# A change to a kernel

A Trainium2 kernel in raw Bass. Each change is traced through the code before it is run; then its result is given, and at the end why.

## The inputs

From the reference program:

~~~python
kernel_name = 'mk_flamingo_gated_d1_seqx_r4_f2d1d1'
~~~

The reference program's inputs, by name, type and shape:

~~~text
x: float32 [8, 512, 256]
ctx_1024: float32 [8, 1024, 256]
mask_BxSxS2_if1: int32 [8, 512, 1024]
g_xattn: float32 [1]
g_ffn: float32 [1]
L0_xattn_Wq: float32 [256, 256]
L0_xattn_bq: float32 [256]
L0_xattn_Wk: float32 [256, 256]
L0_xattn_bk: float32 [256]
L0_xattn_Wv: float32 [256, 256]
L0_xattn_bv: float32 [256]
L0_xattn_Wo: float32 [256, 256]
L0_xattn_bo: float32 [256]
L0_ffn_gate_w: float32 [8, 256]
L0_ffn_wi_gate: float32 [8, 1024, 256]
L0_ffn_wi_up: float32 [8, 1024, 256]
L0_ffn_wo: float32 [8, 256, 1024]
~~~

## The kernel

This version passes the check below. Parts that the changes do not touch are left out, as marked.

~~~python
from contextlib import ExitStack
import concourse.bass as bass
from concourse import mybir
F32 = mybir.dt.float32
F32R = mybir.dt.float32r
BF16 = mybir.dt.bfloat16
I32 = mybir.dt.int32
U32 = mybir.dt.uint32
ALU = mybir.AluOpType
ACT = mybir.ActivationFunctionType
AX_X = mybir.AxisListType.X
P = 128
# ... lines 13 to 16 left out
class Plan:
    def __init__(self, B, S, S2, D, E, F, H=16, topk=32):
        self.B, self.S, self.S2, self.D, self.E, self.F, self.H = B, S, S2, D, E, F, H
# ... lines 20 to 32 left out
        self.TT = B * self.QT
# ... lines 34 to 42 left out
        self.CAP = max(int(N / E * 1.25), 1)
# ... lines 44 to 47 left out
def project(nc, pl, io, scr):
    QT, KB, KD, S, S2, D = pl.QT, pl.KB, pl.KD, pl.S, pl.S2, pl.D
    NH = S2 // 512
    with ExitStack() as ctx:
        sb = lambda name, shape, dt=F32: ctx.enter_context(nc.sbuf_tensor(name, shape, dt))
        psum = lambda name: ctx.enter_context(nc.psum_tensor(name, [P, 512], F32))
        sem = lambda name: ctx.enter_context(nc.semaphore(name))
# ... lines 55 to 59 left out
        xin = sb("p_xin", [P, 2, QT, D])
# ... lines 61 to 75 left out
        w_in = sem("p_w_in")
        x_in = [sem(f"p_x_in{u}") for u in range(2)]
# ... lines 78 to 97 left out
        def _(sp):
            for dst, src in ((wq, io["wqT"]), (wk, io["wkT"]), (wv, io["wvT"])):
                sp.dma_start(dst[:], src.rearrange("(k p) n -> p k n", p=P)).then_inc(w_in, 16)
            for dst, src in ((bq, io["bq"]), (bk, io["bk"])):
                sp.dma_start(dst[:], src).then_inc(w_in, 16)
            sp.dma_start(bv[:], io["bv"].partition_broadcast(P)).then_inc(w_in, 16)
# ... lines 104 to 123 left out
        def _(pool):
# ... lines 125 to 130 left out
            def load(n, u, first):
                if not first:
                    pool.wait_ge(xn_ready, n - 1)
                pool.dma_start(xin[:, u], io["x"][n].rearrange("(t p) d -> p t d", p=P)).then_inc(x_in[u], 16)
                if not first:
                    pool.wait_ge(a_full, (n - 1) * AF)
                pool.dma_start(ctxT[:, u], io["ctxT"][n].rearrange("(k p) s -> p k s", p=P)).then_inc(c_in[u], 16)
            over(pool, pl.B, 2, load)
        @block.tensor
        def _(pe):
            pe.wait_ge(w_in, 16 * 6)
# ... lines 142 to 179 left out
        def _(act):
            act.wait_ge(w_in, 16 * 6)
# ... lines 182 to 207 left out
        def _(dve):
            dve.wait_ge(w_in, 16 * 6)
            nc.vector.tensor_scalar(bqs[:], bq[:], float(pl.DK) ** -0.5, None, ALU.mult).then_inc(bqs_ready, 1)
            dve.wait_ge(const_ready, 2)
            def batch(n, u, first):
                done = [0]
                def link(ins):
                    done[0] += 1
                    ins.then_inc(own, 1)
                    dve.wait_ge(own, done[0])
                dve.wait_ge(x_in[u], 16 if first else (n - u) * 8 + 16)
                for t in range(QT):
                    ins = nc.vector.bn_stats(stats[:, u, t, :], xin[:, u, t, :])
# ... lines 221 to 224 left out
                nc.vector.tensor_scalar(veps[:, u], mv[:, u, :, 1], LN_EPS, None, ALU.add).then_inc(ln_stats, 1)
                for f in range(VF):
# ... lines 227 to 229 left out
                    nc.vector.tensor_tensor(
                        vp[:, u, 2 * f:2 * f + 2, :, 0:pl.DK],
                        ring_v[f % 4][:, :].rearrange("p (i h d) -> p i h d", i=2, h=pl.H),
                        bv[:].rearrange("p (h d) -> p h d", h=pl.H).unsqueeze(1).broadcast_to([P, 2, pl.H, pl.DK]),
                        ALU.add).then_inc(v_used, 1)
# ... lines 235 to 238 left out
                for t in range(QT):
                    ins = nc.vector.tensor_scalar(xn[:, u, t, :], xin[:, u, t, :], mv[:, u, t, 0:1], rstd[:, u, t:t + 1],
# ... lines 241 to 254 left out
def attend(nc, pl, io, scr, keep):
    G, TILES, KB, HG, DK, VW, KR, S, S2, QT = pl.G, pl.TILES, pl.KB, pl.HG, pl.DK, pl.VW, pl.KR, pl.S, pl.S2, pl.QT
# ... lines 257 to 265 left out
    assert pl.TT == pl.ITER and QT == 4 and PAIRS == QT and KB == 8
    with ExitStack() as ctx:
        sb = lambda name, shape, dt=F32: ctx.enter_context(nc.sbuf_tensor(name, shape, dt))
        psum = lambda name, cols=512: ctx.enter_context(nc.psum_tensor(name, [P, cols], F32))
        sem = lambda name: ctx.enter_context(nc.semaphore(name))
# ... lines 271 to 337 left out
        counted = sem("a_counted")
        summed = sem("a_summed")
# ... lines 340 to 348 left out
        def _(sp):
            mask_tiles = io["mask"].rearrange("b (t p) s -> (b t) p s", p=P)
# ... lines 351 to 369 left out
        def _(pe):
# ... lines 371 to 382 left out
            def mark(H, n):
# ... lines 384 to 391 left out
                for i in range(2):
                    k = 2 * n + i
                    keys = slice(k * P, (k + 1) * P)
# ... lines 395 to 401 left out
            def count(T):
                I, i = T // TILES, T % TILES
                if i == 0 and I:
                    pe.wait_ge(summed, I)
# ... lines 406 to 409 left out
                if i == TILES - 1:
                    mm.then_inc(counted, 1)
# ... lines 412 to 455 left out
        def _(act):
# ... lines 457 to 488 left out
            def sum_counts(I):
                act.wait_ge(counted, I + 1)
                if I:
                    act.wait_ge(summed, I)
                nc.scalar.activation(counts[:], ps_c[0:TILES, :], ACT.Copy, accum_out=lows[:, I:I + 1]).then_inc(summed, 1)
# ... lines 494 to 514 left out
        def _(dve):
# ... lines 516 to 550 left out
            def normalise(H):
                I, j = H // HG, H % HG
                dve.wait_ge(recip, H + 1)
                nc.vector.tensor_tensor(attn[:, I // G * QT:(I // G + 1) * QT, (I % G * HG + j) * DK:(I % G * HG + j + 1) * DK],
                                        ps_u[:, 0:QT * VW].rearrange("p (t c) -> p t c", c=VW)[:, :, 0:DK],
                                        rden[:, H % 2, :].unsqueeze(2).broadcast_to([P, QT, DK]), ALU.mult
# ... lines 557 to 585 left out
        def _(pool):
# ... lines 587 to 614 left out
            def step_under(T):
# ... lines 616 to 618 left out
                one = slice(T % 8, T % 8 + 1)
                nc.gpsimd.tensor_scalar(gap[:, one], last, 1.0 + 2.0 ** -23, -2.0 ** -124, ALU.mult, ALU.add
# ... lines 621 to 624 left out
            def sink(T):
# ... lines 626 to 630 left out
                nc.gpsimd.tensor_tensor(left[:, T % 2, :], src, g, ALU.add).then_inc(sunk, 1)
            def find_odd(I):
                m, v = top[:, I % 2], above[:, I % 2]
                last = m[:, :, pl.TOPK - 1:pl.TOPK]
                nc.gpsimd.tensor_tensor(v, last.broadcast_to([P, TILES, 2]), m[:, :, 7:16:8], ALU.subtract
# ... lines 636 to 639 left out
                nc.gpsimd.tensor_tensor(odd[:, I * TILES:(I + 1) * TILES], v[:, :, 0], v[:, :, 1], ALU.add
# ... lines 641 to 669 left out
def repair(nc, pl, io, scr, keep):
# ... lines 671 to 673 left out
    with ExitStack() as ctx:
        sb = lambda name, shape, dt=F32: ctx.enter_context(nc.sbuf_tensor(name, shape, dt))
        psum = lambda name, cols=512: ctx.enter_context(nc.psum_tensor(name, [P, cols], F32))
        sem = lambda name: ctx.enter_context(nc.semaphore(name))
        ones = sb("g_ones", [P, 1])
# ... lines 679 to 682 left out
        mask_bad = sb("g_mask_bad", [1, pl.TT])
# ... lines 684 to 748 left out
        def _(pool):
            nc.gpsimd.memset(ident[:], 0.0).then_inc(made, 1)
            nc.gpsimd.memset(ones[:], 1.0).then_inc(made, 1)
# ... lines 752 to 761 left out
        def _(sp):
            sp.dma_start(flat[:], lows[:]).then_inc(in_flat, 16)
            def tile(I, t, j):
# ... lines 765 to 773 left out
                sp.dma_start(mask[:], io["mask"].rearrange("b (t p) s -> (b t) p s", p=P)[(I // G) * QT + t]
# ... lines 775 to 777 left out
        def _(pe):
            pe.wait_ge(made, 3)
            nc.tensor.matmul(ps_t[0][0:1, 0:NT], ones[:], odd[:], start=True, stop=True).then_inc(sums_ready, 1)
            nc.tensor.matmul(ps_t[1][0:1, 0:pl.TT], ones[:], nonzero[:], start=True, stop=True).then_inc(sums_ready, 1)
# ... lines 782 to 817 left out
        def _(dve):
            V = nc.vector
            count = [0]
            def link(ins):
                count[0] += 1
                ins.then_inc(own, 1)
                dve.wait_ge(own, count[0])
            dve.wait_ge(sums_ready, 2)
            link(V.tensor_scalar(mask_bad[:], ps_t[1][0:1, 0:pl.TT], float(P * S2), None, ALU.not_equal))
# ... lines 827 to 830 left out
            for h, right in ((slice(0, half), P * (S2 - pl.TOPK)), (slice(half, QT), P * (S2 - 2 * pl.TOPK))):
                ins = V.tensor_scalar(of_tile[:, :, h], sums[:, :, h], float(right), None, ALU.not_equal)
            link(ins)
            link(V.scalar_tensor_tensor(out=bad[:], in0=ps_t[0][0:1, 0:NT], scalar=0.0, in1=bad[:], op0=ALU.is_gt,
                                        op1=ALU.max))
            by_mask = mask_bad[:].rearrange("p (b t) -> p b t", t=QT).unsqueeze(2).broadcast_to([1, pl.B, HG, QT])
            for g in range(G):
                part = bad[:].rearrange("p (b g j t) -> p b g j t", g=G, t=QT, j=HG)[:, :, g]
                ins = V.tensor_tensor(part, part, by_mask, ALU.max)
            link(ins)
            link(V.tensor_reduce(number[:], bad[:], AX_X, ALU.add))
            link(V.tensor_copy(total[:], number[:]))
            dve.wait_ge(made, 4)
            link(V.tensor_tensor(bad[:], bad[:], countdown[:], ALU.mult))
            n = dve.value_load(total[0:1, 0:1], min_val=0, max_val=NT)
            with dve.If(n > 0):
                with dve.Fori(0, (n + 7) // 8) as i:
                    dve.sem_clear(own)
                    count[0] = 0
                    link(V.max(eight[:], bad[:]))
                    link(V.match_replace(bad[:], eight[:], bad[:], -1.0))
                    link(V.tensor_scalar(flagged_tiles[:, bass.ds(i * 8 + 1, 8)], eight[:], -1.0, float(NT), ALU.mult, ALU.add))
            dve.sem_inc(free, 1)
            dve.sem_inc(v_free, 1)
            dve.sem_inc(again, 1)
            dve.sem_clear(own)
            dve.sem_inc(flags_ready, 1)
            def select(I, t, j, ahead=None):
                count[0] = 0
                take(dve, in_dve, 16)
                take(dve, cleared)
                take(dve, scored)
                link(V.copy_predicated(s[:], mask[:], ps_s[:]))
                dve.sem_inc(free, 1)
                link(V.max(top[:, 0:8], s[:]))
                V.tensor_scalar(nmax[:], top[:, 0:1], -1.0, None, ALU.mult).then_inc(topped, 1)
                for r in range(pl.ROUNDS):
                    if r:
                        link(V.max(top[:, 8 * r:8 * r + 8], work[:]))
                    if r == pl.ROUNDS - 1 and ahead is not None:
                        take_out()
                    link(V.match_replace(work[:], top[:, 8 * r:8 * r + 8], work[:] if r else s[:], TAKEN))
                if ahead is not None:
                    normalise(*ahead)
                take(dve, expd)
                dve.sem_inc(again, 1)
                V.scalar_tensor_tensor(out=ex[:], in0=work[:], scalar=TAKEN / 2, in1=ex[:], op0=ALU.is_lt, op1=ALU.mult
                                       ).then_inc(probs, 1)
                dve.sem_clear(own)
            def take_out():
                take(dve, out_ready)
                dve.sem_inc(v_free, 1)
                V.tensor_copy(outT[:], ps_o[0:VW, :]).then_inc(out_sb, 1)
            def normalise(I, t, j):
                take(dve, out_turned)
                link(V.reciprocal(rden[:], ps_u[:, DK:DK + 1]))
                link(V.tensor_scalar(attn[:, (I // G) * QT + t, bass.ds((I % G) * (HG * DK) + j * DK, DK)], ps_u[:, 0:DK], rden[:], None, ALU.mult))
            def step(tile, ahead):
                select(*tile, ahead)
            def finish(I, t, j):
                count[0] = 0
                take_out()
                normalise(I, t, j)
            flagged_in_turn(dve, select, step, finish)
def route(nc, pl, io, scr, out, keep):
    B, QT, TT, D, E, KD = pl.B, pl.QT, pl.TT, pl.D, pl.E, pl.KD
    CAP, K2 = pl.CAP, 2
    ROWS = E * K2 * CAP
    GB = 2
    GT = GB * QT
    NG = B // GB
    C = K2 * E
    attn, x1 = keep["attn"], keep["x1"]
    DX = pl.DX
    with ExitStack() as ctx:
        sb = lambda name, shape, dt=F32: ctx.enter_context(nc.sbuf_tensor(name, shape, dt))
        psum = lambda name, cols=512: ctx.enter_context(nc.psum_tensor(name, [P, cols], F32))
        sem = lambda name: ctx.enter_context(nc.semaphore(name))
        xn = sb("r_xn", [P, TT, DX])
        slot_to = sb("r_slot_to", [P, TT, 2], U32)
        wo = sb("r_wo", [P, KD, D])
        gate = sb("r_gate", [P, KD, E])
        bo = sb("r_bo", [P, D])
        g = sb("r_g", [P, 2])
        tg = sb("r_tg", [P, 2])
        ident = sb("r_ident", [P, P])
        upto = sb("r_upto", [P, P])
        ones = sb("r_ones", [P, P])
        lane = sb("r_lane", [P, E])
        xin = sb("r_xin", [P, 2, QT, D])
        aT = sb("r_aT", [P, QT, D])
        xT = sb("r_xT", [P, QT, D])
        stats = sb("r_stats", [P, 2, QT, 6])
        mv = sb("r_mv", [P, 2, QT, 2])
        veps = sb("r_veps", [P, 2, QT])
        std = sb("r_std", [P, 2, QT])
        rstd = sb("r_rstd", [P, 2, QT])
        aO = sb("r_aO", [P, D])
        order = sb("r_order", [P, 2, QT, 8])
        index = sb("r_index", [P, 2, QT, 8], U32)
        logit = sb("r_logit", [P, 2, QT, E])
        best = sb("r_best", [P, TT, 8])
# ... lines 933 to 939 stand in the diff
        first = sb("r_first", [P, TT, K2])
        tmp = sb("r_tmp", [P, TT, K2])
        gap = sb("r_gap", [P, TT])
        e2 = sb("r_e2", [P, TT])
        w1 = sb("r_w1", [P, TT])
        ps_a = [psum(f"r_ps_a{i}") for i in range(2)]
        ps_w = [psum(f"r_ps_w{i}") for i in range(2)]
        ps_x = [psum(f"r_ps_x{i}") for i in range(2)]
        ps_l = psum("r_ps_l")
        ps_n = psum("r_ps_n")
        w_in = sem("r_w_in")
        made = sem("r_made")
        x_in = [sem(f"r_x_in{u}") for u in range(2)]
        a_turned = sem("r_a_turned")
        a_sb = sem("r_a_sb")
        o_full = sem("r_o_full")
        x1_done = sem("r_x1_done")
        x1_kept = sem("r_x1_kept")
        var_done = sem("r_var_done")
        std_done = sem("r_std_done")
        xn_done = sem("r_xn_done")
        x_turned = sem("r_x_turned")
        x_sb = sem("r_x_sb")
        l_full = sem("r_l_full")
        l_sb = sem("r_l_sb")
# ... lines 965 to 971 stand in the diff
        picked = sem("r_picked")
        slots_done = sem("r_slots_done")
        sent = sem("r_sent")
        block = ctx.enter_context(nc.Block())
# ... lines 976 to 990 stand in the diff
            for b in (B - 2, B - 1):
                sp.wait_ge(x1_done, QT * (b + 1))
                keep_x1(b)
            sp.wait_ge(x1_kept, 16 * B)
        @block.gpsimd
        def _(pool):
            nc.gpsimd.memset(ident[:], 0.0).then_inc(made, 1)
            nc.gpsimd.memset(ones[:], 1.0).then_inc(made, 1)
            nc.gpsimd.iota(lane[:], pattern=[[1, E]], base=0, channel_multiplier=0,
                           allow_small_or_imprecise_dtypes=True).then_inc(made, 1)
            nc.gpsimd.iota(xn[:, :, DX - 1].bitcast(I32), pattern=[[P, TT]], base=0, channel_multiplier=1).then_inc(made, 1)
            nc.gpsimd.memset(xn[:, :, DX - 2:DX - 1], 0.0).then_inc(made, 1)
            pool.wait_ge(made, 5)
            nc.gpsimd.affine_select(out=ident[:], in_=ident[:], compare_op=ALU.not_equal, fill=1.0, base=0,
# ... lines 1005 to 1016 stand in the diff
                        pool.indirect_dma_start(
                            out=scr["disp"], out_offset=bass.IndirectOffsetOnAxis(ap=slot_to[:, t, k:k + 1], axis=0),
                            in_=xn[:, t, :], in_offset=None, bounds_check=ROWS - 1, oob_is_err=False).then_inc(sent, 16)
            pool.wait_ge(sent, 16 * TT * K2)
        @block.tensor
        def _(pe):
            pe.wait_ge(w_in, 16 * 5)
            pe.wait_ge(made, 7)
            def outputs(b, u, start):
                for t in range(QT):
                    i = t % 2
                    if i == 0 and not (start and b == 0):
                        pe.wait_ge(a_sb, 2 * b + t // 2 - 1)
                    for k in range(KD):
                        mm = nc.tensor.transpose(ps_a[t // 2][:, i * D + k * P:i * D + (k + 1) * P],
                                                 attn[:, b * QT + t, k * P:(k + 1) * P], ident[:])
                    if i == 1:
                        mm.then_inc(a_turned, 1)
                for t in range(QT):
                    i = t % 2
                    if i == 0:
                        pe.wait_ge(a_sb, 2 * b + t // 2 + 1)
                        if not (start and b == 0):
                            pe.wait_ge(x1_done, QT * (b - 1) + t + 2)
                    for k in range(KD):
                        mm = nc.tensor.matmul(ps_w[t // 2][:, i * D:(i + 1) * D], aT[:, t, k * P:(k + 1) * P], wo[:, k, :],
                                              start=(k == 0), stop=(k == KD - 1))
                    if i == 1:
                        mm.then_inc(o_full, 1)
            def logits(b, u, start):
                for t in range(QT):
                    i = t % 2
                    if i == 0:
                        pe.wait_ge(xn_done, b + 1)
                        if not start:
                            pe.wait_ge(x_sb, 2 * b + t // 2 - 1)
                    for k in range(KD):
                        mm = nc.tensor.transpose(ps_x[t // 2][:, i * D + k * P:i * D + (k + 1) * P],
                                                 xn[:, b * QT + t, k * P:(k + 1) * P], ident[:])
                    if i == 1:
                        mm.then_inc(x_turned, 1)
                if not start:
                    pe.wait_ge(l_sb, b)
                for t in range(QT):
                    pe.wait_ge(x_sb, 2 * b + t // 2 + 1)
                    for k in range(KD):
                        mm = nc.tensor.matmul(ps_l[:, t * E:(t + 1) * E], xT[:, t, k * P:(k + 1) * P], gate[:, k, :],
                                              start=(k == 0), stop=(k == KD - 1))
                mm.then_inc(l_full, 1)
            def step(b, u, start):
                outputs(b, u, start)
                if not (start and b == 0):
                    logits(b - 1, 1 - u, start and b == 1)
                if b and b % GB == 0:
# ... lines 1071 to 1084 stand in the diff
        @block.scalar
        def _(act):
            act.wait_ge(w_in, 16 * 5)
            nc.scalar.activation(tg[:], g[:], ACT.Tanh).then_inc(tanh_done, 1)
            def copies(b, u, start):
                for h in range(2):
                    act.wait_ge(a_turned, 2 * b + h + 1)
                    if not (start and b == 0):
                        act.wait_ge(o_full, 2 * b)
                    nc.scalar.copy(aT[:, 2 * h:2 * h + 2, :].rearrange("p t d -> p (t d)"), ps_a[h][:]).then_inc(a_sb, 1)
            def turned(b, u, start):
                for h in range(2):
                    act.wait_ge(x_turned, 2 * b + h + 1)
                    if not start:
                        act.wait_ge(l_full, b)
                    nc.scalar.copy(xT[:, 2 * h:2 * h + 2, :].rearrange("p t d -> p (t d)"), ps_x[h][:]).then_inc(x_sb, 1)
            def step(b, u, start):
                copies(b, u, start)
                if not (start and b == 0):
                    turned(b - 1, 1 - u, start and b == 1)
                act.wait_ge(var_done, b + 1)
                nc.scalar.activation(std[:, u], veps[:, u], ACT.Sqrt).then_inc(std_done, 1)
                if b and b % GB == 0:
                    odds(b // GB - 1)
            def odds(g):
                n = slice(g * GT, (g + 1) * GT)
                act.wait_ge(e_in, g + 1)
                nc.scalar.activation(e2[:, n], gap[:, n], ACT.Exp).then_inc(e_out, 1)
            over(act, B, 2, step)
            turned(B - 1, 1, False)
            odds(NG - 1)
        @block.vector
        def _(dve):
            count = [0]
            def link(ins):
                count[0] += 1
                ins.then_inc(own, 1)
                dve.wait_ge(own, count[0])
            def residual(b, u, start):
                for t in range(QT):
                    if t % 2 == 0:
                        dve.wait_ge(o_full, 2 * b + t // 2 + 1)
                    link(nc.vector.tensor_tensor(aO[:], ps_w[t // 2][:, t % 2 * D:(t % 2 + 1) * D], bo[:], ALU.add))
                    link(nc.vector.scalar_tensor_tensor(out=x1[:, b * QT + t, :], in0=aO[:], scalar=tg[:, 0:1],
                                                        in1=xin[:, u, t, :], op0=ALU.mult, op1=ALU.add))
                for t in range(QT):
                    ins = nc.vector.bn_stats(stats[:, u, t, :], x1[:, b * QT + t, :])
                link(ins)
                nc.vector.bn_aggr(mv[:, u, 0, :], stats[:, u, 0, :]).then_inc(x1_done, QT)
                for t in range(1, QT):
                    ins = nc.vector.bn_aggr(mv[:, u, t, :], stats[:, u, t, :])
                link(ins)
                nc.vector.tensor_scalar(veps[:, u], mv[:, u, :, 1], LN_EPS, None, ALU.add).then_inc(var_done, 1)
            def choose(b, u, start):
                dve.wait_ge(l_full, b + 1)
                link(nc.vector.tensor_copy(logit[:, u], ps_l[:, 0:QT * E].rearrange("p (t e) -> p t e", e=E)))
                nc.vector.max(order[:, u, 0, :], logit[:, u, 0, :]).then_inc(l_sb, 1)
                for t in range(1, QT):
                    ins = nc.vector.max(order[:, u, t, :], logit[:, u, t, :])
                link(ins)
                for t in range(QT):
                    ins = nc.vector.max_index(index[:, u, t, :], order[:, u, t, :], logit[:, u, t, :])
                link(ins)
                nc.vector.tensor_copy(best[:, bass.ds(b * QT, QT), :], order[:, u])
                link(nc.vector.tensor_copy(which[:, bass.ds(b * QT, QT), :], index[:, u]))
            def norm(b, u, start):
                dve.wait_ge(std_done, b + 1)
                link(nc.vector.reciprocal(rstd[:, u], std[:, u]))
                for t in range(QT):
                    ins = nc.vector.tensor_scalar(xn[:, b * QT + t, 0:D], x1[:, b * QT + t, :], mv[:, u, t, 0:1],
                                                  rstd[:, u, t:t + 1], ALU.subtract, ALU.mult)
                ins.then_inc(xn_done, 1)
            def step(b, u, start):
                if not (start and b == 0):
                    dve.wait_ge(own, count[0])
                    nc.vector.sem_clear(own)
                count[0] = 0
                dve.wait_ge(x_in[u], 16 if start else (b - u) * 8 + 16)
                residual(b, u, start)
                if not (start and b == 0):
                    choose(b - 1, 1 - u, start and b == 1)
                if b and b % GB == 0:
                    mark(b // GB - 1)
                norm(b, u, start)
                if b and b % GB == 0:
                    slots(b // GB - 1)
            def mark(g):
                n = slice(g * GT, (g + 1) * GT)
                nc.vector.tensor_tensor(gap[:, n], best[:, n, 1], best[:, n, 0], ALU.subtract).then_inc(e_in, 1)
                link(nc.vector.tensor_copy(chosen[:, n], which[:, n, 0:K2]))
                for k in range(K2):
                    ins = nc.vector.tensor_tensor(onehot[:, n, k, :], lane[:].unsqueeze(1).broadcast_to([P, GT, E]),
                                                  chosen[:, n, k:k + 1].broadcast_to([P, GT, E]), ALU.is_equal)
                ins.then_inc(hot, 1)
            def slots(g):
                V = nc.vector
                n = slice(g * GT, (g + 1) * GT)
                flat = lambda ap: ap.rearrange("p t k e -> p (t k e)")
# ... lines 1183 to 1188 stand in the diff
                link(V.tensor_reduce(at[:, n], place[:], AX_X, ALU.add))
                link(V.tensor_scalar(valid[:, n], at[:, n], float(CAP), None, ALU.is_le))
                link(V.scalar_tensor_tensor(out=tmp[:, n], in0=at[:, n], scalar=-1.0, in1=valid[:, n], op0=ALU.add,
                                            op1=ALU.mult))
                link(V.tensor_tensor(first[:, n], first[:, n], tmp[:, n], ALU.add))
                link(V.tensor_scalar(tmp[:, n], valid[:, n], -float(1 << 20), float(1 << 20), ALU.mult, ALU.add))
                dve.wait_ge(e_out, g + 1)
                link(V.tensor_scalar(w1[:, n], e2[:, n], 1.0, None, ALU.add))
                link(V.reciprocal(w1[:, n], w1[:, n]))
                link(V.tensor_scalar(w1[:, n], w1[:, n], tg[:, 1:2], None, ALU.mult))
                V.tensor_copy(xn[:, n, D], w1[:, n])
                V.tensor_tensor(xn[:, n, D + 1], w1[:, n], e2[:, n], ALU.mult)
                link(V.tensor_tensor(tmp[:, n], tmp[:, n], first[:, n], ALU.add))
                V.tensor_copy(slot_to[:, n], tmp[:, n]).then_inc(slots_done, 1)
            dve.wait_ge(w_in, 16 * 5)
            dve.wait_ge(tanh_done, 1)
            dve.wait_ge(made, 3)
            over(dve, B, 2, step)
            nc.vector.sem_clear(own)
            count[0] = 0
            choose(B - 1, 1, False)
            V = nc.vector
            mark(NG - 1)
            slots(NG - 1)
def experts(nc, pl, io, scr, out):
    D, E, F, KD, CAP = pl.D, pl.E, pl.F, pl.KD, pl.CAP
    FB = F // P
    RT = 2 if (2 * CAP) % (2 * P) == 0 else 1
    R = RT * P
    NCH = 2 * CAP // R
    DX, XB = pl.DX, 4
    PIECES = 4
    PART = KD * F // PIECES
    assert CAP % P == 0 and FB >= PIECES + 2
    with ExitStack() as ctx:
        sb = lambda name, shape, dt=F32: ctx.enter_context(nc.sbuf_tensor(name, shape, dt))
        psum = lambda name, cols=512: ctx.enter_context(nc.psum_tensor(name, [P, cols], F32))
        sem = lambda name: ctx.enter_context(nc.semaphore(name))
        ident = sb("e_ident", [P, P])
        raw = sb("e_raw", [P, 2, KD * F])
        wh, wl = (sb(n, [P, 2, 3, KD * F], F32R) for n in ("e_wh", "e_wl"))
        assert KD * F == FB * D
        xin = sb("e_xin", [P, XB, RT, DX])
        xh, xl = (sb(n, [P, 2, KD, R], F32R) for n in ("e_xh", "e_xl"))
        th = sb("e_th", [P, 2, R])
        sg = sb("e_sg", [P, 2, R])
        h = sb("e_h", [P, 2, R])
        hh, hl = (sb(n, [P, 2, FB, R], F32R) for n in ("e_hh", "e_hl"))
        y = sb("e_y", [P, 2, RT, D])
        ps_x = psum("e_ps_x")
        ps_gu = [psum(f"e_ps_gu{i}") for i in range(4)]
        ps_y = [psum(f"e_ps_y{i}") for i in range(2)]
        id0 = sem("e_id0")
        ident_ready = sem("e_ident_ready")
        raw_in = [sem(f"e_raw_in{u}") for u in range(2)]
        x_in = [sem(f"e_x_in{u}") for u in range(XB)]
        x_turned = sem("e_x_turned")
        x_high = sem("e_x_high")
        x_cut = sem("e_x_cut")
        w_high = sem("e_w_high")
        w_cut = sem("e_w_cut")
        gu_full = sem("e_gu_full")
        th_done = sem("e_th_done")
        sg_done = sem("e_sg_done")
        h_done = sem("e_h_done")
        h_high = sem("e_h_high")
        h_cut = sem("e_h_cut")
        y_full = sem("e_y_full")
        y_sb = sem("e_y_sb")
        added = sem("e_added")
        block = ctx.enter_context(nc.Block())
        @block.gpsimd
        def _(pool):
            nc.gpsimd.memset(ident[:], 0.0).then_inc(id0, 1)
            pool.wait_ge(id0, 1)
            nc.gpsimd.affine_select(out=ident[:], in_=ident[:], compare_op=ALU.not_equal, fill=1.0, base=0,
                                    pattern=[[-1, P]], channel_multiplier=1).then_inc(ident_ready, 1)
            def add_rows(C):
                pool.wait_ge(y_sb, RT * (C + 1))
                if C:
                    pool.wait_ge(added, 16 * RT * C)
                for r in range(RT):
                    pool.indirect_dma_start(
                        out=out.rearrange("b s d -> (b s) d"),
                        out_offset=bass.IndirectOffsetOnAxis(ap=xin[:, C % XB, r, DX - 1:DX].bitcast(U32), axis=0),
                        in_=y[:, C % 2, r, :], in_offset=None, bounds_check=pl.N - 1, oob_is_err=False,
                        compute_op=ALU.add).then_inc(added, 16)
            for C in range(E * NCH):
                add_rows(C)
            pool.wait_ge(added, 16 * RT * E * NCH)
        @block.sync
        def _(sp):
            def load_weight(e, n):
# ... lines 1282 to 1284 left out
                sp.dma_start(raw[:, (u + n) % 2, :].rearrange("p (k f) -> p k f", k=FB if n == 2 else KD),
                             io[name][e].rearrange("(k p) f -> p k f", p=P)).then_inc(raw_in[(u + n) % 2], 16)
            def load_rows(C):
                if C >= XB:
                    sp.wait_ge(added, 16 * RT * (C - XB + 1))
                sp.dma_start(xin[:, C % XB], scr["disp_c"][C].rearrange("(r p) d -> p r d", p=P)).then_inc(x_in[C % XB], 16)
# ... lines 1291 to 1294 left out
            for C in range(E * NCH):
# ... lines 1296 to 1298 left out
                if e + 1 < E and c == 0:
                    load_weight(e + 1, 0)
                    load_weight(e + 1, 1)
                if e + 1 < E and c == NCH - 1:
                    load_weight(e + 1, 2)
        @block.tensor
        def _(pe):
            pe.wait_ge(ident_ready, 1)
            def turn(C, first):
                pe.wait_ge(x_in[C % XB], 16 * (C // XB + 1))
                if not first:
                    pe.wait_ge(x_cut, C)
                for k in range(KD):
                    for r in range(RT):
                        mm = nc.tensor.transpose(ps_x[:, k * R + r * P:k * R + (r + 1) * P],
                                                 xin[:, C % XB, r, k * P:(k + 1) * P], ident[:])
# ... lines 1315 to 1322 left out
            def up(C, s, u, start):
                pe.wait_ge(x_cut, C + 1)
                for f in range(FB):
# ... lines 1326 to 1328 left out
                    for i in range(2):
                        part = [slice(k * F + f * P, k * F + (f + 1) * P) for k in range(KD)]
# ... lines 1331 to 1334 left out
            def down(C, s, u, start):
# ... lines 1336 to 1338 left out
                for r in range(RT):
                    rows = slice(r * P, (r + 1) * P)
# ... lines 1341 to 1353 left out
            over(pe, E, 2, expert)
            for q in (2 * NCH - 2, 2 * NCH - 1):
                down((E - 2) * NCH + q, q % 2, 1, False)
        @block.scalar
        def _(act):
# ... lines 1359 to 1374 left out
            def weigh(C):
                act.wait_ge(y_full, C + 1)
                if C >= 2:
                    act.wait_ge(added, 16 * RT * (C - 1))
                for r in range(RT):
                    k = (C % NCH * RT + r) * P // CAP
                    nc.scalar.activation(y[:, C % 2, r, :], ps_y[C % 2][:, r * D:(r + 1) * D], ACT.Identity,
                                         scale=xin[:, C % XB, r, D + k:D + k + 1]).then_inc(y_sb, 1)
            over(act, E, 2, expert)
            for C in (E * NCH - 2, E * NCH - 1):
                weigh(C)
        @block.vector
        def _(dve):
# ... lines 1388 to 1403 left out
            def cut_weight(e, u, n, i):
                part = slice(i * PART, (i + 1) * PART)
# ... lines 1406 to 1409 left out
            def expert(e, u, start, last=False):
                for c in range(NCH):
# ... lines 1412 to 1417 left out
                    for f in range(FB):
# ... lines 1419 to 1422 left out
                        nc.vector.scalar_tensor_tensor(out=sg[:, f % 2, :], in0=th[:, f % 2, :], scalar=1.0,
                                                       in1=ps_gu[f % 4][:, 0:R], op0=ALU.add, op1=ALU.mult).then_inc(sg_done, 1)
# ... lines 1425 to 1446 left out
            with dve.Fori(1, E // 2 - 1) as r:
                expert(2 * r + 1, 1, False)
                expert(2 * r + 2, 0, False)
            expert(E - 1, 1, False, last=True)
def build(nc, io, out):
    B, S, D = io["x"].shape
    S2 = io["ctxT"].shape[2]
    E, _, F = io["wgT"].shape
    pl = Plan(B, S, S2, D, E, F)
    dram = lambda name, shape, dt=F32: nc.dram_tensor(name, shape, dt, kind="Internal").ap()
    scr = {
# ... lines 1458 to 1460 left out
        "disp": dram("scr_disp", (E * 2 * pl.CAP, pl.DX)),
    }
    project(nc, pl, io, scr)
# ... lines 1464 to 1466 left out
    with ExitStack() as ctx:
        sb = lambda name, shape, dt=F32: ctx.enter_context(nc.sbuf_tensor(name, shape, dt))
        keep = {}
        with ExitStack() as inner:
            keep["attn"] = inner.enter_context(nc.sbuf_tensor("attn", [P, pl.TT, D], F32))
# ... lines 1472 to 1474 left out
            keep["nonzero"] = inner.enter_context(nc.sbuf_tensor("nonzero", [P, pl.TT], F32))
            flat = scr["disp"].rearrange("r d -> (r d)")
            scr["disp_z"] = flat.rearrange("(i p n) -> i p n", i=pl.ITER // 2, p=P)
            attend(nc, pl, io, scr, keep)
            repair(nc, pl, io, scr, keep)
            route(nc, pl, io, scr, out, keep)
        R = 2 * P if (2 * pl.CAP) % (2 * P) == 0 else P
        scr["disp_c"] = scr["disp"].rearrange("(c r) d -> c r d", r=R)
        experts(nc, pl, io, scr, out)
def lay_out(inputs):
# ... lines 1485 to 1487 left out
    D = a["x"].shape[2]
# ... lines 1489 to 1491 left out
    return {
# ... lines 1493 to 1504 left out
        "bo": c(a["L0_xattn_bo"]),
# ... lines 1506 to 1510 left out
def kernel(**inputs):
# ... lines 1512 to 1516 left out
    arrays, io = {}, {}
    for name, a in lay_out(inputs).items():
        arrays[f"in_{name}"] = a
        io[name] = nc.dram_tensor(f"in_{name}", a.shape, _mybir.dt.from_np(a.dtype), kind="ExternalInput").ap()
    shape = _np.asarray(inputs["x"]).shape
    out = nc.dram_tensor("out_0", shape, F32, kind="ExternalOutput").ap()
    build(nc, io, out)
    r = _run(nc, [arrays], core_ids=[0])
    return r.results[0]["out_0"]
~~~

## The check

Each version is built for the chip and then run in the instruction-level simulator with its race detector on. The run must end, and the outputs must be finite and agree with the reference within bounds. A version can fail by a data race, a semaphore race, a deadlock, NaN or inf, wrong values, a read of memory that it has not written, or a refusal by the build. The simulator fills memory that was never written with NaN and refuses most reads of bytes that still belong to an earlier tile.

## Change 1, to the kernel above

~~~diff
--- before.py
+++ after.py
@@ -933,7 +933,8 @@
         which = sb("r_which", [P, TT, 8], U32)
         chosen = sb("r_chosen", [P, TT, K2])
         onehot = sb("r_onehot", [P, TT, K2, E])
-        sofar = sb("r_sofar", [P, TT + 1, K2, E])
+        here = sb("r_here", [P, NG, C])
+        sofar = sb("r_sofar", [P, NG, C])
         place = sb("r_place", [P, GT, K2, E])
         at = sb("r_at", [P, TT, K2])
         valid = sb("r_valid", [P, TT, K2])
@@ -965,7 +966,7 @@
         tanh_done = sem("r_tanh_done")
         own = sem("r_own")
         hot = sem("r_hot")
-        added = sem("r_added")
+        summed = sem("r_summed")
         counted = sem("r_counted")
         e_in = sem("r_e_in")
         e_out = sem("r_e_out")
@@ -976,15 +977,17 @@
         @block.sync
         def _(sp):
             sp.dma_start(wo[:], io["woT"].rearrange("(k p) n -> p k n", p=P)).then_inc(w_in, 16)
+            sp.dma_start(xin[:, 0], io["x"][0].rearrange("(t p) d -> p t d", p=P)).then_inc(x_in[0], 16)
+            sp.dma_start(bo[:], io["bo"].partition_broadcast(P)).then_inc(w_in, 16)
             sp.dma_start(gate[:], io["gateT"].rearrange("(k p) n -> p k n", p=P)).then_inc(w_in, 16)
-            sp.dma_start(bo[:], io["bo"].partition_broadcast(P)).then_inc(w_in, 16)
             for i, name in enumerate(("g_xattn", "g_ffn")):
                 sp.dma_start(g[:, i:i + 1], io[name][0].partition_broadcast(P)).then_inc(w_in, 16)
             def load(b, u, start):
                 if not start:
                     sp.wait_ge(x1_done, QT * (b - 1))
                     keep_x1(b - 2)
-                sp.dma_start(xin[:, u], io["x"][b].rearrange("(t p) d -> p t d", p=P)).then_inc(x_in[u], 16)
+                if b:
+                    sp.dma_start(xin[:, u], io["x"][b].rearrange("(t p) d -> p t d", p=P)).then_inc(x_in[u], 16)
             def keep_x1(b):
                 sp.dma_start(out[b].rearrange("(t p) d -> p t d", p=P), x1[:, bass.ds(b * QT, QT), :]).then_inc(x1_kept, 16)
             over(sp, B, 2, load)
@@ -1005,12 +1008,8 @@
                                     pattern=[[-1, P]], channel_multiplier=1).then_inc(made, 1)
             nc.gpsimd.affine_select(out=upto[:], in_=ones[:], compare_op=ALU.is_ge, fill=0.0, base=0,
                                     pattern=[[1, P]], channel_multiplier=-1).then_inc(made, 1)
-            nc.gpsimd.memset(sofar[:, 0], 0.0).then_inc(added, 1)
+            nc.gpsimd.memset(sofar[:, 0], 0.0).then_inc(summed, 1)
             for g in range(NG):
-                pool.wait_ge(hot, g + 1)
-                for t in range(g * GT, (g + 1) * GT):
-                    pool.wait_ge(added, t + 1)
-                    nc.gpsimd.tensor_tensor(sofar[:, t + 1], sofar[:, t], onehot[:, t], ALU.add).then_inc(added, 1)
                 pool.wait_ge(slots_done, g + 1)
                 for t in range(g * GT, (g + 1) * GT):
                     for k in range(K2):
@@ -1071,14 +1070,17 @@
                     places(b // GB - 1)
             def places(g):
                 pe.wait_ge(hot, g + 1)
-                pe.wait_ge(added, g * GT + GT)
+                pe.wait_ge(summed, g + 1)
                 if g:
                     pe.wait_ge(picked, g)
-                tiles = slice(g * GT, (g + 1) * GT)
-                nc.tensor.matmul(ps_n[:, 0:GT * C], upto[:], onehot[:, tiles].rearrange("p t k e -> p (t k e)"),
-                                 start=True, stop=False)
-                nc.tensor.matmul(ps_n[:, 0:GT * C], ones[:], sofar[:, tiles].rearrange("p t k e -> p (t k e)"),
-                                 start=False, stop=True).then_inc(counted, 1)
+                t0 = g * GT
+                wide = lambda n: onehot[:, t0:t0 + n].rearrange("p t k e -> p (t k e)")
+                nc.tensor.matmul(ps_n[:, 0:GT * C], upto[:], wide(GT), start=True, stop=False)
+                for d in range(1, GT):
+                    nc.tensor.matmul(ps_n[:, d * C:GT * C], ones[:], wide(GT - d), start=False, stop=False)
+                nc.tensor.matmul(ps_n[:, 0:GT * C].rearrange("p (t c) -> p t c", c=C), ones[:],
+                                 sofar[:, g].unsqueeze(1).broadcast_to([P, GT, C]), start=False, stop=True
+                                 ).then_inc(counted, 1)
             over(pe, B, 2, step)
             logits(B - 1, 1, False)
             places(NG - 1)
@@ -1183,6 +1185,10 @@
                 link(V.tensor_scalar(first[:, n], chosen[:, n], float(K2 * CAP), None, ALU.mult))
                 link(V.tensor_scalar(first[:, n, 1], first[:, n, 1], float(CAP), None, ALU.add))
                 dve.wait_ge(hot, g + 1)
+                if g + 1 < NG:
+                    link(V.tensor_reduce(here[:, g], onehot[:, n].rearrange("p t k e -> p (k e) t"), AX_X, ALU.add))
+                    dve.wait_ge(summed, g + 1)
+                    V.tensor_tensor(sofar[:, g + 1], sofar[:, g], here[:, g], ALU.add).then_inc(summed, 1)
                 dve.wait_ge(counted, g + 1)
                 V.tensor_tensor(flat(place[:]), ps_n[:, 0:GT * C], flat(onehot[:, n]), ALU.mult).then_inc(picked, 1)
                 dve.wait_ge(picked, g + 1)
~~~

### Trace

1. The diff, hunk by hunk.
 - Buffers: `sofar` shrinks from `[P, TT + 1, K2, E]` to `[P, NG, C]`; `here` `[P, NG, C]` is new.
 - Semaphores: `added` (r_added) is replaced by `summed` (r_summed).
 - Sync queue: the load of `xin[:, 0]` moves ahead of the `bo` load, `bo` moves ahead of `gate`, and `load` skips its transfer at b = 0.
 - Pool: the memset of `sofar[:, 0]` now signals `summed`; the wait on `hot` and the chain of adds go.
 - Tensor: `places` waits on `summed`, then issues 1 + (GT-1) + 1 matmuls into `ps_n`.
 - Vector: `slots` gains a reduction into `here[:, g]`, a wait on `summed`, and an add into `sofar[:, g + 1]`.

2. Sync queue counts. The increments of `w_in` come from wo, bo, gate and two g columns: five times 16 = 80, and the waits are `16 * 5`. The moved load increments `x_in[0]` by 16 and b = 0 no longer does, so the total before b = 2 stays 16. The vector wait at b = 0 is 16. At b = 2, u = 0 it is (2-0)*8+16 = 32, met by two loads. At b = 1, u = 1 it is 16; at b = 3 it is (3-1)*8+16 = 32. Each semaphore counts one buffer slot, and the load at b = 2 first waits `x1_done >= QT * 1`, which follows the vector wait for 16. Two loads of one slot are therefore never in flight together, so the partial-increment danger that the Trainium skill's DMA page describes does not arise here.

3. Could `if b:` meet a runtime index? The helper `over` is not printed. The route steps on three engines already test `if b and b % GB == 0` under the same call `over(..., B, 2, step)`, so the new test asks nothing of `b` that those lines do not. With b = 0 in the first trip the early load stands in for it exactly once.

4. Is `xin[:, 0]` free when it is loaded early? It belongs to route's own allocations, the transfer was already unguarded for b = 0, and no other instruction in route writes that buffer. Only its place in the issue order among five unrelated destinations changes.

5. Removed Pool work. The waits that go are `hot >= g + 1` and `added >= t + 1`. What remains on Pool reads `slot_to` and `xn` after `slots_done >= g + 1`. `slots_done` is signalled on the final copy to `slot_to`, issued after that group's waits on `hot`, `picked` and `e_out`. Does the indirect transfer lose an ordering? The `xn` columns D and D+1 are written before the linked add whose completion Vector waits for, and that link stays. Pool's `made` increments remain five, then two: 7, as `pe.wait_ge(made, 7)` wants.

6. The first reader of each new slot. `sofar[:, 0]` is written by Pool and signalled as `summed` = 1. At g = 0 Vector waits `summed >= 1`, reads `sofar[:, 0]`, writes `sofar[:, 1]` and signals 2. At g = 1 it waits for 2 before reading slot 1, closing its own read-after-write, which the Trainium skill's VectorE page says program order does not close. The last group has `g + 1 < NG` false, so slot NG is never addressed; slots 0 to NG-1 exist. `here[:, g]` is written by the linked reduction, whose `own` wait precedes the add that reads it.

7. Can different increments meet one wait on `summed`? Pool contributes only the first. Vector's first increment follows a wait for that one, and each later one follows a wait for its predecessor. The values 1, 2, ..., NG come in one fixed order and there is no clear, so each threshold has one meaning. The added `link` uses `count` and waits at once, so later clears of `own` find nothing outstanding.

8. Does Vector read `onehot` too early? The line `dve.wait_ge(hot, g + 1)` stands immediately above the new reduction. Each group has its own slice of `onehot` and of `here`, so no earlier slot is overwritten. Tensor reads the same `onehot` bytes at the same time, read against read.

9. Deadlock. `places(g)` needs `summed >= g + 1`. For g = 0 this is the Pool memset, which waits only on `made`. For g = 1 it is signalled in `slots(0)`, and the add comes before `dve.wait_ge(counted, 1)`, so it needs no `counted` result from Tensor. `slots(NG - 2)` supplies NG before `places(NG - 1)` in the tail. No cycle appears.

10. The arithmetic. GT = 2*4 = 8. The first matmul gives tile t the inclusive prefix inside its own tile. At d = 1, output columns C to 8C receive the full counts of tiles 0 to 6; tile 3 receives tile 2. At d = 4, tiles 4 to 7 receive tiles 0 to 3. At d = 7 only tile 7 receives tile 0. So tile t collects tiles 0 to t-1 once each. The final product adds the partition sum of `sofar[:, g]`, all earlier groups, to every tile. That equals the old per-tile running sum, and the values are small integers in fp32.

11. Are the PSUM flags sound? Only the first matmul has `start=True`, over all 8C columns; it clears the bank's bits and sets those columns. All later writes lie inside them with `start=False`, so they accumulate, as the Trainium skill's PSUM page states. `ps_n` is one 512-column bank, and 8C columns were already written there. Vector reads after `counted`, signalled by the last matmul, and matmuls complete in program order. The next group's first write waits `picked >= g`. No simultaneous bank access is left.

12. Operand shapes. `here[:, g]` is [P, C]; the reduction input is [P, C, 8] with merged (k e) contiguous and t stepping C, all in SBUF. The broadcast moving operand is [P, 8, C] with a zero step in a free dimension, and the output view is split to the same [P, 8, C]. Partition comes from dimension 0 in each. The widths 7C down to C fit one bank, and offsets d*C*4 bytes are fp32-aligned. `C` and `NG` are defined before the allocations. Replacing TT+1 rows by 2*NG rows of C, with TT = 8*NG, reduces the space.

13. Weighing. The riskiest new access is Vector's read and extension of `sofar`, shared by three engines; `dve.wait_ge(summed, g + 1)` and `pe.wait_ge(summed, g + 1)` close it. The next is the partial-column accumulation, closed by the initial full-width `start=True`. No fault is found, so the forecast is that the version meets the check.

Verdict before the run: it passes the check (chance of passing: 90 in 100).

### Result

The version passed the check. It also gave the right result on a Trainium2 chip.

## Why change 1 passed

A near version failed with a data race:

~~~text
RaceCondition: Single-core race (core 0)
READ(r_sofar) without proper synchronization with prior op WRITE(r_sofar) which is Pool instruction #2475, but this READ is only synchronized with Pool instructions through #2474.
Prior Instruction I-45903 :  PL Memset out=[dt.float32@r_sofar_set:[[64, 128], [1, 16]]] mode=Const constant=0  update:S[r_summed]++1
Current Instruction I-46805 : DVE TensorTensor wait:S[r_own]>=19 out=[dt.float32@r_sofar_set+16:[[64, 128], [1, 16]]] in=[dt.float32@r_sofar_set:[[64, 128], [1, 16]], dt.float32@r_here_set:[[64, 128], [1, 16]]] op=AluOpType.add  update:S[r_summed]++1
~~~

From that version to this one:

~~~diff
--- before.py
+++ after.py
@@ -1188,4 +1188,5 @@
                 if g + 1 < NG:
                     link(V.tensor_reduce(here[:, g], onehot[:, n].rearrange("p t k e -> p (k e) t"), AX_X, ALU.add))
+                    dve.wait_ge(summed, g + 1)
                     V.tensor_tensor(sofar[:, g + 1], sofar[:, g], here[:, g], ALU.add).then_inc(summed, 1)
                 dve.wait_ge(counted, g + 1)
~~~

The place that could most easily have broken is Vector's first read of `sofar[:, 0]`. Pool writes those bytes with the memset that signals `summed`, and Vector reads them in `V.tensor_tensor(sofar[:, g + 1], sofar[:, g], here[:, g], ALU.add)`. The line `dve.wait_ge(summed, g + 1)` keeps this right.

The near version differs only by lacking that wait. Its message names the pair. I-45903 is the Pool Memset that updates `r_summed`, and I-46805 is the DVE TensorTensor that reads the same 16 columns while waiting only on `S[r_own]>=19`, which covers Vector's own reduction. The memset is Pool instruction #2475, and the read is ordered only through #2474.

Vector's waits on `made` and `hot` do not cover the memset: `made` is signalled by earlier Pool instructions, and `hot` by Vector itself.

At g = 0 the wait for 1 covers the memset. At g = 1 and later it covers Vector's preceding add into the slot being read. On the Tensor side `pe.wait_ge(summed, g + 1)` covers the same slot.

The rule comes from the message: a read must be synchronized with the prior write of those bytes. The Trainium skill's overview says likewise that the engines run in parallel and synchronize only through semaphores.

The trace in hindsight. The forecast was right. Step 6 decided it by tracing slot 0 from Pool's memset to Vector's read, and step 13 named that access and the wait that closes it; the near version fails on exactly this pair.

One step is false. Step 4 says "no other instruction in route writes that buffer", but `load` writes `xin[:, u]` with u = 0 again at b = 2 and at later even b. Step 2 already closes those by `sp.wait_ge(x1_done, QT * (b - 1))`, 4 at b = 2.

Step 3 leaned on `over`, which is not printed; the passing build settles that `if b:` is accepted there. The recounts of `made` (7), of `w_in` (80) and of the tile sums hold.

To carry over. When a running sum moves from the engine that zeroes it to another engine, check that the new reader waits on the semaphore of the initial memset; earlier waits on other semaphores may stop one instruction short of it.
